# A change to a kernel

A Trainium2 kernel in raw Bass. Each change is traced through the code before it is run; then its result is given, and at the end why.

## The inputs

The reference program's inputs, by name, type and shape:

~~~text
dense_ctx: float32 [2048, 16]
ids: int32 [2048, 39]
tbl_0: float32 [1250, 16]
tbl_1: float32 [1250, 16]
tbl_2: float32 [125000, 16]
tbl_3: float32 [125000, 16]
tbl_4: float32 [12500, 16]
tbl_5: float32 [125000, 16]
tbl_6: float32 [125000, 16]
tbl_7: float32 [125000, 16]
tbl_8: float32 [1250, 16]
tbl_9: float32 [12500, 16]
tbl_10: float32 [12500, 16]
tbl_11: float32 [12500, 16]
tbl_12: float32 [12500, 16]
tbl_13: float32 [12500, 16]
tbl_14: float32 [1000, 16]
tbl_15: float32 [1000, 16]
tbl_16: float32 [125000, 16]
tbl_17: float32 [12500, 16]
tbl_18: float32 [1000, 16]
tbl_19: float32 [1000, 16]
tbl_20: float32 [1250, 16]
tbl_21: float32 [12500, 16]
tbl_22: float32 [1250, 16]
tbl_23: float32 [12500, 16]
tbl_24: float32 [12500, 16]
tbl_25: float32 [1250, 16]
tbl_26: float32 [125000, 16]
tbl_27: float32 [125000, 16]
tbl_28: float32 [1250, 16]
tbl_29: float32 [1250, 16]
tbl_30: float32 [12500, 16]
tbl_31: float32 [12500, 16]
tbl_32: float32 [12500, 16]
tbl_33: float32 [125000, 16]
tbl_34: float32 [125000, 16]
tbl_35: float32 [1250, 16]
tbl_36: float32 [125000, 16]
tbl_37: float32 [1250, 16]
tbl_38: float32 [1250, 16]
W_top1: float32 [272, 512]
b_top1: float32 [512]
W_top2: float32 [512, 256]
b_top2: float32 [256]
W_top3: float32 [256, 1]
L0_rec_w0: float32 [39, 39, 128]
L0_rec_w1: float32 [39, 64, 128]
L0_rec_w2: float32 [39, 64, 128]
L0_rec_b0: float32 [128]
L0_rec_b1: float32 [128]
L0_rec_b2: float32 [128]
~~~

## The kernel

This version passes the check below. Lines that stand in the diff are not repeated here, as marked.

~~~python
import concourse.bass as bass
from concourse import mybir
from contextlib import ExitStack
F32 = mybir.dt.float32
F32R = mybir.dt.float32r
I32 = mybir.dt.int32
ALU = mybir.AluOpType
ACT = mybir.ActivationFunctionType
BATCH, NF, D, S, K1 = 2048, 39, 16, 128, 64
DENSE, H1, H2 = 16, 512, 256
TB = 128
TILES = BATCH // TB
DC = 4
CPT = D // DC
N = DC * TB
R2 = 2 * NF
NO = 3
R0 = NO * NF
# ... lines 19 to 49 stand in the diff
            return ctx.enter_context(nc.sbuf_tensor(name, shape, dt))
        def pb(name, shape):
            return ctx.enter_context(nc.psum_tensor(name, shape, F32))
        def sem(name):
            return ctx.enter_context(nc.semaphore(name))
        ids_sb = sb("ids_sb", [TB, TILES, NF], I32)
        idx = sb("idx", [TB, NF], I32)
# ... lines 57 to 119 stand in the diff
        m2_read = sem("m2_read")
# ... lines 121 to 154 stand in the diff
            for layer in range(3):
                pool.memset(direct[:, layer], 0.0).then_inc(folds, 3)
            pool.memset(ident[:, :], 0.0).then_inc(idx_ready, 1)
            pool.wait_ge(idx_ready, 1)
            pool.affine_select(out=ident[:, :], in_=ident[:, :], compare_op=ALU.not_equal, fill=1.0, base=0,
                               pattern=[[-1, 128]], channel_multiplier=1).then_inc(idx_ready, 1)
            pool.wait_ge(ids_in, 16)
            def settle():
                pool.sem_inc(settled, 1)
            def pick_ids(T):
                settle()
                pool.tensor_copy(idx[:, :], ids_sb[:, bass.ds(T, 1), :].rearrange("p a f -> p (a f)"))\
                    .then_inc(idx_ready, 1)
                pool.wait_ge(idx_ready, T + 3)
                settle()
            def gather(f):
                pool.indirect_dma_start(emb[:, f, :], None, tables[f],
                                        bass.IndirectOffsetOnAxis(ap=idx[:, f:f + 1], axis=0)).then_inc(gathered, 16)
            def split_emb(T):
                pool.wait_ge(gathered, (T + 1) * (16 * NF))
                settle()
                src = emb[:, :, :].rearrange("p f d -> p d f")
                pool.tensor_copy(emb2[:, :, 0, :].bitcast(F32R), src).then_inc(high_done, 1)
                pool.wait_ge(high_done, T + 1)
                pool.tensor_tensor(emb2[:, :, 1, :].bitcast(F32R), src, emb2[:, :, 0, :], ALU.subtract)\
                    .then_inc(emb2_ready, 1)
            def fold(n, layer, T, q):
                rows, col = {0: (slice(0, K1), 0), 1: (slice(K1, S), 0), 2: (slice(0, S), 1)}[layer]
                pool.wait_ge(z_read, Z_CREDIT + n + 1)
                r = direct[rows, layer]
                h = half[rows]
                f = feat[rows, col, bass.ds(T * TB, TB)]
                pool.tensor_tensor(h, r[:, 0:2], r[:, 2:4], ALU.add).then_inc(folds, 1)
                pool.wait_ge(folds, FOLD_CREDIT + 3 * n + 1)
                settle()
                if q == 0:
                    pool.tensor_tensor(f, h[:, 0], h[:, 1], ALU.add).then_inc(folds, 2)
                else:
                    pool.tensor_tensor(f, f, h[:, 0], ALU.add).then_inc(folds, 1)
                    pool.wait_ge(folds, FOLD_CREDIT + 3 * n + 2)
                    settle()
                    pool.tensor_tensor(f, f, h[:, 1], ALU.add).then_inc(folds, 1)
                pool.wait_ge(folds, FOLD_CREDIT + 3 * n + 3)
                settle()
            pick_ids(0)
# ... lines 200 to 298 stand in the diff
                        act.wait_ge(m1_ready, 4 * s + m + 1)
                        if s >= 2:
                            act.wait_ge(m2_ready, 2 * (s - 1))
                        act.activation(h1[:, s % 2, m, :], xb_ps[:, m // 2, m % 2, :], ACT.Relu,
                                       bias=bt1[:, m:m + 1]).then_inc(m1_read, 1)
                if 1 <= s <= BATCH // N:
                    for m in range(H2 // 128):
                        act.wait_ge(m2_ready, 2 * (s - 1) + m + 1)
                        if s >= 3:
                            act.wait_ge(m3_ready, s - 2)
                        act.activation(h2[:, (s - 1) % 2, m, :], z_ps[:, m, :], ACT.Relu,
                                       bias=bt2[:, m:m + 1]).then_inc(m2_read, 1)
                if s >= 2:
                    act.wait_ge(m3_ready, s - 1)
# ... lines 313 to 479 stand in the diff
                    for m in range(H1 // 128):
                        if s:
                            pe.wait_ge(m1_read, 4 * (s - 1) + m + 1)
                        o_ = xb_ps[:, m // 2, m % 2, :]
                        for t in range(2):
                            pe.matmul(o_, wt1[:, t, m * 128:(m + 1) * 128], feat[:, t, cols], start=t == 0, stop=False)
                        if s == 0 and m == 0:
                            pe.wait_ge(dense_in, 16)
                        pe.matmul(o_, wt1d[:, m * 128:(m + 1) * 128], dense[:, cols], start=False, stop=True)\
                            .then_inc(m1_ready, 1)
                if 1 <= s <= BATCH // N:
                    pe.wait_ge(m1_read, 4 * s)
                    for m in range(H2 // 128):
                        if s >= 2:
                            pe.wait_ge(m2_read, 2 * (s - 2) + m + 1)
                        for t in range(H1 // 128):
                            i = pe.matmul(z_ps[:, m, :], wt2[:, t, m * 128:(m + 1) * 128], h1[:, (s - 1) % 2, t, :],
                                          start=t == 0, stop=t == H1 // 128 - 1)
                        i.then_inc(m2_ready, 1)
                if s >= 2:
                    pe.wait_ge(m2_read, 2 * (s - 1))
                    if s >= 3:
                        pe.wait_ge(m3_read, s - 2)
                    for t in range(H2 // 128):
                        i = pe.matmul(aux_ps[0:1, :], wt3[:, t:t + 1], h2[:, (s - 2) % 2, t, :],
                                      start=t == 0, stop=t == H2 // 128 - 1)
                    i.then_inc(m3_ready, 1)
def kernel(**inputs):
    import numpy as np
# ... lines 509 to 541 stand in the diff
        "dense": np.ascontiguousarray(a["dense_ctx"].T),
        "wt1": a["W_top1"], "bt1": np.ascontiguousarray(a["b_top1"].reshape(H1 // 128, 128).T),
# ... lines 544 to 555 stand in the diff
~~~

## The check

Each version is built for the chip and then run in the instruction-level simulator with its race detector on. The run must end, and the outputs must be finite and agree with the reference within bounds. A version can fail by a data race, a semaphore race, a deadlock, NaN or inf, wrong values, a read of memory that it has not written, or a refusal by the build. The simulator fills memory that was never written with NaN and refuses most reads of bytes that still belong to an earlier tile. The race detector takes semaphore waits and drains, with what follows from them, as order. Queue order serves between TensorE's matmuls and transposes, except in the row-tile case below; on another engine it does not order a compute instruction's write after an earlier compute instruction's read, whatever the distance. It also counts as data races, when nothing orders them, two engines on one PSUM bank and 32-partition quadrant, reads included; two matmuls from different row tiles of one tiling mode into one bank and quadrant; and two Pool instructions in which different Q7 cores both read or both write the same 16 partitions, the cores being counted from each operand's start partition. A wait on an engine's compute instruction covers its earlier compute instructions. Most reads of SBUF or PSUM bytes last written under another tensor's name are refused, padding included.

## Change 1, to the kernel above

~~~diff
--- before.py
+++ after.py
@@ -19,31 +19,36 @@
 T0 = 7
 LAST0 = 2 * NF
 T1 = 20
-P1, P0, P2 = 10, 4, 10
-STEPS = P1 + P0 + P2
-L1, L0, L2 = 0, P1, P1 + P0
-SPLIT = set()
+PAIRS = T1 // 2
+PRE = 4
+L1B, L2, STEPS = PAIRS - PRE, PAIRS, 2 * PAIRS
+SPLIT = {0, 1, 2, 4, 5, 6, 7, 8, 10, 11, 12, 13, 15, 16, 17, 18}
 SEL_AHEAD, COPY_AHEAD = 6, 4
-SEL_AHEAD0 = 2
+assert SEL_AHEAD - 2 == PRE == COPY_AHEAD
 RING = 4
-AUX_T, AUX_B = 2, 6
-COPY_T, COPY_B = 6, 9
-RELU0_AT = 17
+XSLOTS = PAIRS + PRE
+TRANSPOSE_AT, X2_AT = 0, 2
+SUM_AT = [3, 5, 7, 9, 11, 12, 14]
+SQUARE_LAG, CONTRACT_LAG = 2, 3
+RELU2_AT, RELU1_AT, RELU0_AT = 3, 9, 19
 SPL = sorted(SPLIT)
-NS = len(SPL)
-PLAIN = [k for k in range(STEPS) if k not in SPLIT and not L0 <= k < L2]
-SELS = P1 + P0
+PLAIN = [k for k in range(STEPS) if k not in SPLIT]
+NS, NS_PRE = len(SPL), sum(L1B <= k < L2 for k in SPL)
 CREDIT = 2
+FOLD_CREDIT = 9
 Z_CREDIT = 1
-FOLD_CREDIT = 9
-def step_no(c, k, last=False):
-    return P0 + STEPS * c + k - (P0 if last and k >= L2 else 0)
-def splits_to(c, k):
-    return NS * c + sum(1 for s in SPL if s <= k)
-def group_no(c, layer, last=False):
-    return 3 * c + {1: 1, 0: 2, 2: 2 if last else 3}[layer]
-PT = dict(step=STEPS * CPT, split=NS * CPT, group=3 * CPT, sel=SELS * CPT, copy=P1 * CPT, aux=2 * CPT)
-def build(nc, ids, tables, sel_d, w0a_d, w0b_d, w1_d, w2_d, b_d, dense_d, wt1_d, bt1_d, wt2_d, bt2_d, wt3_d, out):
+AUX = 1 + T0
+PER = dict(step=STEPS * CPT, split=NS * CPT, group=3 * CPT, sel=PAIRS * CPT, aux=AUX * CPT)
+def step_no(c, k, end=False):
+    return PRE + STEPS * c + k - (PRE if end and k >= L2 else 0)
+def splits_to(c, k, end=False):
+    return NS_PRE + NS * c + sum(s <= k for s in SPL) - (NS_PRE if end and k >= L2 else 0)
+def group_no(c, layer, skipped=0):
+    return 3 * c + {2: 1, 1: 2, 0: 3}[layer] - skipped
+def x_slot(chunk, p):
+    return PRE * (chunk % 2) + p if p < PRE else PRE + p
+def build(nc, ids, tables, sel0_d, sel1_d, inc_d, w0a_d, w0b_d, w1_d, w2_d, b_d, dense_d, wt1_d, bt1_d, wt2_d, bt2_d,
+          wt3_d, out):
     ctx = ExitStack()
     with ctx:
         def sb(name, shape, dt=F32):
@@ -57,63 +62,72 @@
         emb = sb("emb", [TB, NF, D])
         emb2 = sb("emb2", [TB, D, 2, NF])
         x2 = sb("x2", [R2, 2, N], F32R)
-        sel = sb("sel", [R2, T0 + 1 + T1, 128], F32R)
-        base = sb("base", [R0, N])
-        xb = sb("xb", [128, T1, N])
-        xk1 = sb("xk1", [128, N])
+        sel0 = sb("sel0", [R2, T0, R0], F32R)
+        sel1 = sb("sel1", [R2, T1, 128], F32R)
+        sq = sb("sq", [R0, 2, N])
+        xb = sb("xb", [128, XSLOTS, 2, N])
+        xk1 = sb("xk1", [128, 2, N])
         xk2 = sb("xk2", [128, N])
         P = sb("P", [128, RING, 2, N])
-        Ph = sb("Ph", [128, RING if NS else 1, 2, N if NS else 2], F32R)
-        Pl = sb("Pl", [128, RING if NS else 1, 2, N if NS else 2], F32R)
+        Ph = sb("Ph", [128, RING, 2, N], F32R)
+        Pl = sb("Pl", [128, RING, 2, N], F32R)
         w0 = sb("w0", [R0, T0, S])
         wp = sb("wp", [128, len(PLAIN), 2, S])
-        wh = sb("wh", [128, max(NS, 1), 2, S], F32R)
-        wl = sb("wl", [128, max(NS, 1), 2, S], F32R)
+        wh = sb("wh", [128, NS, 2, S], F32R)
+        wl = sb("wl", [128, NS, 2, S], F32R)
         bias = sb("bias", [S, 3])
         direct = sb("direct", [128, 3, DC, TB])
         half = sb("half", [128, 2, TB])
         feat = sb("feat", [128, 2, BATCH])
         ident = sb("ident", [128, 128])
-        wt1 = sb("wt1", [128, 2, H1])
-        wt1d = sb("wt1d", [DENSE, H1])
-        wt2 = sb("wt2", [128, H1 // 128, H2])
         wt3 = sb("wt3", [128, H2 // 128])
         bt1 = sb("bt1", [128, H1 // 128])
         bt2 = sb("bt2", [128, H2 // 128])
-        y_sb = sb("y_sb", [1, BATCH])
-        xflat = xb[:, :, :].rearrange("p t n -> p (t n)")
-        n_sel = (T0 + 1 + T1) * 128
-        sel_st = xflat[0:R2, 0:n_sel].rearrange("p (t m) -> p t m", m=128)
-        w0b_st = xflat[0:R0, n_sel:n_sel + T0 * S].rearrange("p (t m) -> p t m", m=S)
-        o = n_sel + T0 * S
-        w_st = xflat[:, o:o + max(NS, 1) * 2 * S].rearrange("p (q j m) -> p q j m", j=2, m=S)
-        h1 = xb[:, 0:8, :].rearrange("p (u m) n -> p u m n", u=2)
-        h2 = xb[:, 8:12, :].rearrange("p (u m) n -> p u m n", u=2)
-        dense = xb[0:DENSE, 12:16, :].rearrange("p t n -> p (t n)")
+        xflat = xb[:, :, :, :].rearrange("p q j n -> p (q j n)")
+        at = [0]
+        def stage(rows, a, b):
+            at[0] += a * b
+            return xflat[0:rows, at[0] - a * b:at[0]].rearrange("p (a b) -> p a b", b=b)
+        sel0_st, sel1_st, inc = stage(R2, T0, R0), stage(R2, T1, 128), stage(R0, T0, NF)
+        w0a_st, w0b_st = stage(R0, T0, S), stage(R0, T0, S)
+        w_st = stage(128, NS, 2 * S).rearrange("p q (j m) -> p q j m", j=2)
+        xt = xb[:, :, :, :].rearrange("p q j n -> p (q j) n")
+        wt1 = xt[:, 0:2, :]
+        wt1d = xt[0:DENSE, 2, :]
+        wt2 = xt[:, 3:5, :].rearrange("p a (b n) -> p (a b) n", n=H2)
+        h1 = xt[:, 8:16, :].rearrange("p (u m) n -> p u m n", u=2)
+        dense = xt[0:DENSE, 16:20, :].rearrange("p t n -> p (t n)")
+        h2 = xt[:, 20:24, :].rearrange("p (u m) n -> p u m n", u=2)
+        y_sb = xt[0:1, 24:28, :].rearrange("p t n -> p (t n)")
         xb_ps = pb("xb_ps", [128, 2, 2, N])
         z_ps = pb("z_ps", [128, 2, N])
+        z0_ps = pb("z0_ps", [128, N])
         aux_ps = pb("aux_ps", [128, N])
         ids_in = sem("ids_in")
         weights_in = sem("weights_in")
-        weights_act = sem("weights_act")
-        weights_ready = sem("weights_ready")
+        parts_made = sem("parts_made")
+        weights_made = sem("weights_made")
+        incident = sem("incident")
         idx_ready = sem("idx_ready")
         gathered = sem("gathered")
         high_done = sem("high_done")
         emb2_ready = sem("emb2_ready")
+        settled = sem("settled")
         aux_ready = sem("aux_ready")
-        aux_copied = sem("aux_copied")
+        aux_read = sem("aux_read")
         sel_ready = sem("sel_ready")
         xb_copied = sem("xb_copied")
         products = sem("products")
         rounded = sem("rounded")
         low_ready = sem("low_ready")
         steps_done = sem("steps_done")
+        squares_done = sem("squares_done")
         xk1_ready = sem("xk1_ready")
         xk2_ready = sem("xk2_ready")
         z_read = sem("z_read")
         folds = sem("folds")
         dense_in = sem("dense_in")
+        mlp_in = sem("mlp_in")
         m1_ready = sem("m1_ready")
         m1_read = sem("m1_read")
         m2_ready = sem("m2_ready")
@@ -121,34 +135,32 @@
         m3_ready = sem("m3_ready")
         m3_read = sem("m3_read")
         out_done = sem("out_done")
-        settled = sem("settled")
         block = ctx.enter_context(nc.Block())
-        w12 = {1: w1_d, 2: w2_d}
         def dram_pair(k):
-            layer, p = (1, k) if k < L0 else (2, k - L2)
-            return w12[layer][:, 2 * p:2 * p + 2, :]
-        n_loads = 4 + len(PLAIN) + NS + 6
+            if k >= L2:
+                return w2_d[:, 2 * (k - L2):2 * (k - L2) + 2, :]
+            p = (k + PRE) % PAIRS
+            return w1_d[:, 2 * p:2 * p + 2, :]
+        n_loads = 9 + STEPS
+        all_steps = TILES * PER["step"]
         @block.sync
         def _(sp):
             sp.dma_start(ids_sb[:, :, :], ids.rearrange("(t p) f -> p t f", p=TB)).then_inc(ids_in, 16)
-            sp.dma_start(sel_st, sel_d).then_inc(weights_in, 16)
-            sp.dma_start(w0[:, :, :], w0a_d).then_inc(weights_in, 16)
-            sp.dma_start(w0b_st, w0b_d).then_inc(weights_in, 16)
-            sp.dma_start(bias[:, :], b_d).then_inc(weights_in, 16)
+            for dst, src in ((w0a_st, w0a_d), (w0b_st, w0b_d), (inc, inc_d), (sel0_st, sel0_d), (sel1_st, sel1_d),
+                             (bias[:, :], b_d), (wt3[:, :], wt3_d), (bt1[:, :], bt1_d), (bt2[:, :], bt2_d)):
+                sp.dma_start(dst, src).then_inc(weights_in, 16)
             for q, k in enumerate(SPL):
                 sp.dma_start(w_st[:, q], dram_pair(k)).then_inc(weights_in, 16)
             for q, k in enumerate(PLAIN):
                 sp.dma_start(wp[:, q], dram_pair(k)).then_inc(weights_in, 16)
-            sp.dma_start(wt1[:, :, :], wt1_d[0:256, :].rearrange("(t p) n -> p t n", p=128)).then_inc(weights_in, 16)
-            sp.dma_start(wt1d[:, :], wt1_d[256:272, :]).then_inc(weights_in, 16)
-            sp.dma_start(wt2[:, :, :], wt2_d.rearrange("(t p) n -> p t n", p=128)).then_inc(weights_in, 16)
-            sp.dma_start(wt3[:, :], wt3_d).then_inc(weights_in, 16)
-            sp.dma_start(bt1[:, :], bt1_d).then_inc(weights_in, 16)
-            sp.dma_start(bt2[:, :], bt2_d).then_inc(weights_in, 16)
-            sp.wait_ge(products, CREDIT + TILES * PT["step"])
+            sp.wait_ge(products, CREDIT + PRE + all_steps - STEPS)
+            sp.dma_start(wt1, wt1_d[0:256, :].rearrange("(t p) n -> p t n", p=128)).then_inc(mlp_in, 16)
+            sp.dma_start(wt1d, wt1_d[256:272, :]).then_inc(mlp_in, 16)
+            sp.dma_start(wt2, wt2_d.rearrange("(t p) n -> p t n", p=128)).then_inc(mlp_in, 16)
+            sp.wait_ge(products, CREDIT + all_steps - (PAIRS - PRE - 2))
             sp.dma_start(dense, dense_d).then_inc(dense_in, 16)
             sp.wait_ge(m3_read, BATCH // N)
-            sp.dma_start(out.rearrange("(a n) o -> a (n o)", a=1), y_sb[:, :]).then_inc(out_done, 16)
+            sp.dma_start(out.rearrange("(a n) o -> a (n o)", a=1), y_sb).then_inc(out_done, 16)
             sp.wait_ge(out_done, 16)
         @block.gpsimd
         def _(pool):
@@ -200,99 +212,123 @@
             for f in range(NF):
                 gather(f)
             split_emb(0)
-            fold(0, 0, 0, 0)
-            def tile(T, last):
+            for g in range(2):
+                fold(g, 0, 0, g)
+            def tile(T, first=False, last=False):
                 if not last:
                     pool.wait_ge(emb2_ready, T + 1)
                     pick_ids(T + 1)
+                G = T * PER["group"] + 1
                 for c in range(CPT):
-                    end = last and c == CPT - 1
-                    G = T * PT["group"]
-                    fold(G + group_no(c, 1), 1, T, c)
-                    if not end:
-                        fold(G + group_no(c, 0), 0, T + (c + 1) // CPT, (c + 1) % CPT)
-                    if not last and c < 3:
-                        for f in range(13 * c, 13 * c + 13):
+                    skipped = int(last and c == CPT - 1)
+                    if not (first and c == 0):
+                        fold(G + group_no(c, 2, skipped), 2, T - (c == 0), (c - 1) % CPT)
+                    if not last and c < 2:
+                        for f in range(20 * c, min(20 * c + 20, NF)):
                             gather(f)
-                        pool.wait_ge(gathered, 16 * (NF * (T + 1) + 13 * (c + 1)))
-                    if not last and c == 2:
-                        pool.wait_ge(aux_ready, T * PT["aux"] + 2 * c + 3)
+                        pool.wait_ge(gathered, 16 * (NF * (T + 1) + min(20 * c + 20, NF)))
+                    fold(G + group_no(c, 1, skipped), 1, T, c)
+                    if not last and c == 1:
+                        pool.wait_ge(aux_ready, T * PER["aux"] + AUX * (c + 2) + 1)
                         split_emb(T + 1)
-                    fold(G + group_no(c, 2, end), 2, T, c)
-            with pool.Fori(0, TILES - 1) as T:
-                tile(T, False)
-            tile(TILES - 1, True)
+                    if not (last and c >= 2):
+                        fold(G + group_no(c, 0), 0, T + (c + 2) // CPT, (c + 2) % CPT)
+            tile(0, first=True)
+            with pool.Fori(1, TILES - 1) as T:
+                tile(T)
+            tile(TILES - 1, last=True)
+            fold(TILES * PER["group"] - 1, 2, TILES - 1, CPT - 1)
         @block.scalar
         def _(act):
             act.wait_ge(weights_in, 16 * n_loads)
-            act.activation(sel[:, :, :], sel_st, ACT.Copy).then_inc(weights_act, 1)
-            act.activation(y_sb[0:1, 0:1], bias[0:1, 0:1], ACT.Copy).then_inc(z_read, Z_CREDIT)
-            if NS:
-                act.activation(wh[:, :, :, :], w_st, ACT.Copy).then_inc(weights_act, 1)
-            def copy_aux(number, dst, rows):
+            act.activation(sel0[:, :, :], sel0_st, ACT.Copy).then_inc(parts_made, 1)
+            act.activation(sel1[:, :, :], sel1_st, ACT.Copy).then_inc(parts_made, 1)
+            act.activation(wh[:, :, :, :], w_st, ACT.Copy).then_inc(parts_made, 1)
+            act.activation(half[0:1, 0, 0:1], bias[0:1, 0:1], ACT.Copy).then_inc(z_read, Z_CREDIT)
+            def copy_x2(number, slot):
                 act.wait_ge(aux_ready, number + 1)
-                act.activation(dst, aux_ps[0:rows, :], ACT.Copy).then_inc(aux_copied, 1)
-            def copy_xb(T, c, p):
-                act.wait_ge(sel_ready, T * PT["sel"] + P0 + SELS * c + p + 1)
-                act.activation(xb[:, 2 * p:2 * p + 2, :], xb_ps[:, (P0 + SELS * c + p) % 2], ACT.Copy)\
-                    .then_inc(xb_copied, 1)
-            def relu(T, c, layer, last=False):
-                n = group_no(c, layer, last) if c >= 0 else 0
-                end = {1: L0, 0: L2, 2: STEPS}[layer] - 1
-                z = z_ps[:, n % 2]
-                act.wait_ge(steps_done, T * PT["step"] + step_no(c, end, last) + 1 if c >= 0 else P0)
+                act.activation(x2[:, slot, :], aux_ps[0:R2, :], ACT.Copy).then_inc(aux_read, 1)
+            def square(number, t):
+                rows = LAST0 if t == T0 - 1 else R0
+                act.wait_ge(aux_ready, number + 1)
+                act.activation(sq[0:rows, t % 2, :], aux_ps[0:rows, :], ACT.Square).then_inc(aux_read, 1)
+            def copy_xb(T, v, slot):
+                act.wait_ge(sel_ready, T * PER["sel"] + v + 1)
+                act.activation(xb[:, slot], xb_ps[:, v % 2], ACT.Copy).then_inc(xb_copied, 1)
+            def round_(T, s):
+                act.wait_ge(products, T * PER["step"] + s + 1 + CREDIT)
+                act.activation(Ph[:, s % RING], P[:, s % RING], ACT.Copy).then_inc(rounded, 1)
+            def relu(layer, chunk, n, before, z):
                 lo, hi = slice(0, K1), slice(K1, S)
                 b = bias[:, layer:layer + 1]
                 if layer < 2:
-                    xk, ready = ((xk1, xk1_ready), (xk2, xk2_ready))[layer]
+                    xk, ready = ((xk1[:, chunk % 2], xk1_ready), (xk2, xk2_ready))[layer]
                     act.activation(xk[lo, :], z[lo], ACT.Relu, bias=b[lo])
                     act.activation(xk[hi, :], z[lo], ACT.Relu, bias=b[lo]).then_inc(ready, 1)
                 rows_in = slice(0, S) if layer == 2 else hi
                 rows_out = (lo, hi, slice(0, S))[layer]
-                n = T * PT["group"] + n
-                if c >= 0:
-                    act.wait_ge(folds, FOLD_CREDIT + 3 * (n - (2 if layer == 0 or (last and layer == 2) else 3)) + 1)
-                else:
-                    act.wait_ge(folds, FOLD_CREDIT)
+                act.wait_ge(folds, FOLD_CREDIT + (3 * before + 1 if before is not None else 0))
                 act.activation(direct[rows_out, layer].rearrange("p d b -> p (d b)"), z[rows_in], ACT.Relu,
                                bias=b[rows_in]).then_inc(z_read, 1)
-            copy_aux(0, x2[:, 0, :], R2)
-            copy_aux(1, base[:, :], R0)
-            act.wait_ge(weights_ready, 1 + bool(NS))
-            for p in range(COPY_AHEAD):
-                copy_xb(0, 0, p)
-            relu(0, -1, 0)
-            def tile(T, last):
+            act.wait_ge(weights_made, 4)
+            for g in range(2):
+                copy_x2(AUX * g, g)
+                for t in range(T0):
+                    square(AUX * g + 1 + t, t)
+                for v in (0, 1) if g == 0 else range(2, PRE):
+                    copy_xb(0, v, v)
+                act.wait_ge(squares_done, g + 1)
+                relu(0, g, g, g - 1 if g else None, z0_ps)
+            for s in range(PRE):
+                if s < COPY_AHEAD:
+                    copy_xb(0, PRE + s, x_slot(0, PRE + s))
+                if L1B + s in SPLIT:
+                    round_(0, s)
+            def tile(T, first=False, last=False):
+                G = T * PER["group"] + 1
                 for c in range(CPT):
                     end = last and c == CPT - 1
+                    no0 = last and c >= 2
+                    skipped = int(end)
                     for k in range(STEPS):
-                        if end and L0 <= k < L2:
-                            continue
-                        if k + COPY_AHEAD < P1:
-                            p = k + COPY_AHEAD
-                            act.wait_ge(products, T * PT["step"] + step_no(c - 1, L2 + p) + 1 + CREDIT)
-                            copy_xb(T, c, p)
-                        if k + COPY_AHEAD >= STEPS and not end:
-                            p = k + COPY_AHEAD - STEPS
-                            act.wait_ge(products, T * PT["step"] + step_no(c, L2 + p) + 1 + CREDIT)
-                            copy_xb(T, c + 1, p)
-                        if k == COPY_T and not end:
-                            copy_aux(T * PT["aux"] + 2 * c + 2, x2[:, (c + 1) % 2, :], R2)
-                        if k == COPY_B and not end:
-                            copy_aux(T * PT["aux"] + 2 * c + 3, base[:, :], R0)
-                        if k in SPLIT:
-                            s = step_no(c, k, end)
-                            act.wait_ge(products, T * PT["step"] + s + 1 + CREDIT)
-                            act.activation(Ph[:, s % RING], P[:, s % RING], ACT.Copy).then_inc(rounded, 1)
-                        if k == L0 - 1:
-                            relu(T, c, 1, end)
-                        if k == RELU0_AT and not end:
-                            relu(T, c, 0)
-                        if k == STEPS - 1:
-                            relu(T, c, 2, end)
-            with act.Fori(0, TILES - 1) as T:
-                tile(T, False)
-            tile(TILES - 1, True)
+                        v = k + COPY_AHEAD
+                        if v < PAIRS and not (end and v >= L1B):
+                            if v < L1B:
+                                act.wait_ge(products, T * PER["step"] + step_no(c - 1, L2 + PRE + v) + 1 + CREDIT)
+                                copy_xb(T, PRE + PAIRS * c + v, x_slot(c, PRE + v))
+                            else:
+                                copy_xb(T, PRE + PAIRS * c + v, x_slot(c + 1, v - L1B))
+                        if v >= STEPS and not end:
+                            v -= STEPS
+                            act.wait_ge(products, T * PER["step"] + step_no(c, L2 + PRE + v) + 1 + CREDIT)
+                            copy_xb(T, PRE + PAIRS * (c + 1) + v, x_slot(c + 1, PRE + v))
+                        aux = T * PER["aux"] + AUX * (c + 2)
+                        if k == X2_AT and not no0:
+                            copy_x2(aux, c % 2)
+                        if k - SQUARE_LAG in SUM_AT and not no0:
+                            t = SUM_AT.index(k - SQUARE_LAG)
+                            square(aux + 1 + t, t)
+                        if k == RELU2_AT and not (first and c == 0):
+                            act.wait_ge(steps_done, T * PER["step"] + step_no(c - 1, STEPS - 1) + 1)
+                            n = G + group_no(c, 2, skipped)
+                            relu(2, c - 1, n, None if first and c == 1 else n - 3 + skipped, z_ps[:, (c - 1) % 2])
+                        if k == RELU1_AT:
+                            act.wait_ge(steps_done, T * PER["step"] + step_no(c, L1B - 1) + 1)
+                            n = G + group_no(c, 1, skipped)
+                            relu(1, c, n, None if first and c == 0 else n - 3 + skipped, z_ps[:, c % 2])
+                        if k in SPLIT and not (end and L1B <= k < L2):
+                            round_(T, step_no(c, k, end))
+                        if k == RELU0_AT and not no0:
+                            act.wait_ge(squares_done, T * CPT + c + 3)
+                            n = G + group_no(c, 0)
+                            relu(0, c + 2, n, n - (2 if first and c == 0 else 3), z0_ps)
+            tile(0, first=True)
+            with act.Fori(1, TILES - 1) as T:
+                tile(T)
+            tile(TILES - 1, last=True)
+            act.wait_ge(steps_done, all_steps)
+            n = TILES * PER["group"] - 1
+            relu(2, CPT - 1, n, n - 2, z_ps[:, (CPT - 1) % 2])
             for s in range(BATCH // N + 2):
                 if s < BATCH // N:
                     for m in range(H1 // 128):
@@ -313,167 +349,180 @@
                     act.activation(y_sb[0:1, (s - 2) * N:(s - 1) * N], aux_ps[0:1, :], ACT.Copy).then_inc(m3_read, 1)
         @block.vector
         def _(dve):
-            dve.memset(half[:, 0, 0:1], 0.0).then_inc(products, CREDIT)
+            dve.memset(half[:, 1, 0:1], 0.0).then_inc(products, CREDIT)
             dve.wait_ge(weights_in, 16 * n_loads)
-            dve.tensor_tensor(w0[:, :, :], w0[:, :, :], w0b_st, ALU.add).then_inc(weights_ready, 1)
-            if NS:
-                dve.wait_ge(weights_act, 2)
-                dve.tensor_tensor(wl[:, :, :, :], w_st, wh[:, :, :, :], ALU.subtract).then_inc(weights_ready, 1)
-            def product(s, T, k, c):
-                out_ = P[:, s % RING]
-                if k < L0:
-                    dve.wait_ge(xb_copied, T * PT["copy"] + P1 * c + k + 1)
-                    a, b, rows = xb[:, 2 * k:2 * k + 2, :], xk1, 128
-                elif k < L2:
-                    j = k - L0
-                    if c < 0:
-                        dve.wait_ge(sel_ready, j + 1)
-                        a = xb_ps[:, j % 2]
-                    else:
-                        dve.wait_ge(sel_ready, T * PT["sel"] + P0 + SELS * c + P1 + j + 1)
-                        a = xb_ps[:, (P0 + SELS * c + P1 + j) % 2]
-                    b, rows = base, R0
-                else:
-                    a, b, rows = xb[:, 2 * (k - L2):2 * (k - L2) + 2, :], xk2, 128
-                n = 2
-                if k == L2 - 1:
-                    rows, n = LAST0, 1
-                dve.tensor_tensor(out_[0:rows, 0:n], a[0:rows, 0:n],
-                                  b[0:rows, :].unsqueeze(1).broadcast_to([rows, n, N]), ALU.mult)\
+            dve.tensor_tensor(w0a_st, w0a_st, w0b_st, ALU.add).then_inc(weights_made, 1)
+            dve.wait_ge(weights_made, 1)
+            dve.tensor_scalar(w0[:, :, :], w0a_st, 0.5, None, ALU.mult).then_inc(weights_made, 1)
+            dve.wait_ge(parts_made, 3)
+            dve.tensor_tensor(wl[:, :, :, :], w_st, wh[:, :, :, :], ALU.subtract).then_inc(weights_made, 1)
+            dve.wait_ge(incident, 1)
+            dve.wait_ge(weights_made, 2)
+            dve.scalar_tensor_tensor(out=w0[0:NF, 0, :], in0=aux_ps[0:NF, 0:S], scalar=-0.5, in1=w0a_st[0:NF, 0, :],
+                                     op0=ALU.mult, op1=ALU.add).then_inc(weights_made, 1)
+            def product(T, s, slot, xk):
+                dve.tensor_tensor(P[:, s % RING], xb[:, slot], xk.unsqueeze(1).broadcast_to([128, 2, N]), ALU.mult)\
                     .then_inc(products, 1)
-            dve.wait_ge(aux_copied, 2)
-            for j in range(P0):
-                product(j, 0, L0 + j, -1)
-            def tile(T, last):
+            def low(T, s, count):
+                dve.wait_ge(rounded, T * PER["split"] + count)
+                dve.tensor_tensor(Pl[:, s % RING], P[:, s % RING], Ph[:, s % RING], ALU.subtract)\
+                    .then_inc(low_ready, 1)
+            dve.wait_ge(xk1_ready, 1)
+            for s in range(PRE):
+                dve.wait_ge(xb_copied, s + 1)
+                product(0, s, s, xk1[:, 0])
+                if s and L1B + s - 1 in SPLIT:
+                    low(0, s - 1, sum(L1B <= q < L1B + s for q in SPL))
+            if L2 - 1 in SPLIT:
+                low(0, PRE - 1, NS_PRE)
+            def tile(T, last=False):
                 for c in range(CPT):
                     end = last and c == CPT - 1
+                    waiting = None
                     for k in range(STEPS):
-                        if end and L0 <= k < L2:
+                        if end and L1B <= k < L2:
                             continue
                         s = step_no(c, k, end)
-                        if k == L1:
-                            dve.wait_ge(xk1_ready, T * CPT + c + 1)
-                        if k == L0:
-                            dve.wait_ge(aux_copied, T * PT["aux"] + 2 * c + 4)
+                        if k == L1B:
+                            dve.wait_ge(xk1_ready, T * CPT + c + 2)
                         if k == L2:
                             dve.wait_ge(xk2_ready, T * CPT + c + 1)
-                        dve.wait_ge(steps_done, T * PT["step"] + s - RING + 1)
-                        product(s, T, k, c)
-                        if k - 1 in SPLIT:
-                            r = s - 1
-                            dve.wait_ge(rounded, T * PT["split"] + splits_to(c, k - 1))
-                            dve.tensor_tensor(Pl[:, r % RING], P[:, r % RING], Ph[:, r % RING], ALU.subtract)\
-                                .then_inc(low_ready, 1)
+                        if k < L2:
+                            dve.wait_ge(xb_copied, T * PER["sel"] + PRE + PAIRS * c + k + 1)
+                        dve.wait_ge(steps_done, T * PER["step"] + s - RING + 1)
+                        if k < L1B:
+                            product(T, s, x_slot(c, PRE + k), xk1[:, c % 2])
+                        elif k < L2:
+                            product(T, s, x_slot(c + 1, k - L1B), xk1[:, (c + 1) % 2])
+                        else:
+                            product(T, s, x_slot(c, k - L2), xk2[:, :])
+                        if waiting:
+                            low(T, *waiting)
+                        waiting = (s, splits_to(c, k, end)) if k in SPLIT else None
+                    if waiting:
+                        low(T, *waiting)
             with dve.Fori(0, TILES - 1) as T:
-                tile(T, False)
-            tile(TILES - 1, True)
+                tile(T)
+            tile(TILES - 1, last=True)
         @block.tensor
         def _(pe):
-            def select(number, which, tiles, rows, wait):
-                if wait:
-                    pe.wait_ge(*wait)
-                for j, t in enumerate(tiles):
-                    m = pe.matmul(xb_ps[0:rows, number % 2, j, :], sel[:, t, 0:rows], which, start=True, stop=True)
-                m.then_inc(sel_ready, 1)
-            def tiles0(j):
-                return [2 * j, 2 * j + 1] if j < P0 - 1 else [2 * j]
-            def transposes(c, quarter):
+            def transposes(quarter):
                 for d in range(DC):
                     m = pe.transpose(aux_ps[0:R2, d * TB:(d + 1) * TB],
                                      emb2[:, quarter * DC + d, :, :].rearrange("p a f -> p (a f)"), ident[:, :])
                 m.then_inc(aux_ready, 1)
-            def base_rows(slot):
-                pe.matmul(aux_ps[0:R0, :], sel[:, T0, 0:R0], x2[:, slot, :], start=True, stop=True)\
+            def sums(t, slot):
+                rows = LAST0 if t == T0 - 1 else R0
+                pe.matmul(aux_ps[0:rows, :], sel0[:, t, 0:rows], x2[:, slot, :], start=True, stop=True)\
                     .then_inc(aux_ready, 1)
-            def contract0(s, j, z):
-                for i, t in enumerate(tiles0(j)):
-                    rows = LAST0 if t == T0 - 1 else R0
-                    m = pe.matmul(z, w0[0:rows, t, :], P[0:rows, s % RING, i, :], start=t == 0, stop=t == T0 - 1)
+            def contract0(t):
+                rows = LAST0 if t == T0 - 1 else R0
+                m = pe.matmul(z0_ps[:, :], w0[0:rows, t, :], sq[0:rows, t % 2, :], start=t == 0, stop=t == T0 - 1)
+                if t == T0 - 1:
+                    m.then_inc(squares_done, 1)
+            def select(v, p, slot):
+                for j in range(2):
+                    m = pe.matmul(xb_ps[:, v % 2, j, :], sel1[:, 2 * p + j, :], x2[:, slot, :], start=True, stop=True)
+                m.then_inc(sel_ready, 1)
+            def contract(T, s, k, count, z, start, stop):
+                if k not in SPLIT:
+                    pe.wait_ge(products, T * PER["step"] + s + 1 + CREDIT)
+                    for j in range(2):
+                        m = pe.matmul(z, wp[:, PLAIN.index(k), j, :], P[:, s % RING, j, :], start=start and j == 0,
+                                      stop=stop and j == 1)
+                else:
+                    q = SPL.index(k)
+                    pe.wait_ge(rounded, T * PER["split"] + count)
+                    for j in range(2):
+                        for i, w in enumerate((wh, wl)):
+                            pe.matmul(z, w[:, q, j, :], Ph[:, s % RING, j, :], start=start and i + j == 0, stop=False)
+                    pe.wait_ge(low_ready, T * PER["split"] + count)
+                    for j in range(2):
+                        m = pe.matmul(z, wh[:, q, j, :], Pl[:, s % RING, j, :], start=False, stop=stop and j == 1)
                 m.then_inc(steps_done, 1)
+            pe.wait_ge(weights_in, 16 * n_loads)
+            pe.wait_ge(weights_made, 1)
+            for t in range(T0):
+                m = pe.matmul(aux_ps[0:NF, 0:S], inc[:, t, :], w0a_st[:, t, :], start=t == 0, stop=t == T0 - 1)
+            m.then_inc(incident, 1)
+            pe.wait_ge(weights_made, 4)
+            pe.wait_ge(parts_made, 2)
             pe.wait_ge(idx_ready, 2)
             pe.wait_ge(emb2_ready, 1)
-            transposes(-1, 0)
-            pe.wait_ge(weights_act, 1 + bool(NS))
-            pe.wait_ge(weights_ready, 1 + bool(NS))
-            pe.wait_ge(weights_in, 16 * n_loads)
-            pe.wait_ge(aux_copied, 1)
-            base_rows(0)
-            for j in range(P0):
-                if j < 2:
-                    select(j, x2[:, 0, :], tiles0(j), R0, None)
-            for j in range(P0):
-                pe.wait_ge(products, CREDIT + j + 1)
-                contract0(j, j, z_ps[:, 0, :])
-                if j + 2 < P0:
-                    select(j + 2, x2[:, 0, :], tiles0(j + 2), R0, None)
-            for p in range(SEL_AHEAD):
-                wait = (products, CREDIT + p + 3) if p < 2 else (xb_copied, p - 1)
-                select(P0 + p, x2[:, 0, :], [T0 + 1 + 2 * p, T0 + 2 + 2 * p], 128, wait)
-            def tile(T, last):
+            for g in range(2):
+                if g:
+                    pe.wait_ge(aux_read, AUX * g)
+                transposes(g)
+                for t in range(T0):
+                    pe.wait_ge(aux_read, AUX * g + 1 + t)
+                    sums(t, g)
+                    if t:
+                        if t == 1:
+                            pe.wait_ge(z_read, Z_CREDIT + g)
+                        contract0(t - 1)
+                pe.wait_ge(aux_read, AUX * (g + 1))
+                contract0(T0 - 1)
+                for v in (0, 1) if g == 0 else range(2, PRE):
+                    if v >= 2:
+                        pe.wait_ge(xb_copied, v - 1)
+                    select(v, v, 0)
+            for s in range(-2, PRE):
+                v = s + SEL_AHEAD
+                pe.wait_ge(xb_copied, v - 1)
+                select(v, v, 0)
+                if s >= 0:
+                    contract(0, s, L1B + s, sum(L1B <= q <= L1B + s for q in SPL), z_ps[:, 0, :], s == 0, False)
+            def tile(T, first=False, last=False):
+                G = T * PER["group"] + 1
                 for c in range(CPT):
                     end = last and c == CPT - 1
-                    def select1(cc, p):
-                        if p < 2:
-                            wait = (products, T * PT["step"] + step_no(cc - 1, L0 + P0 - 2 + p) + 1 + CREDIT)
-                        else:
-                            wait = (xb_copied, T * PT["copy"] + P1 * cc + p - 1)
-                        select(P0 + SELS * cc + p, x2[:, cc % 2, :], [T0 + 1 + 2 * p, T0 + 2 + 2 * p], 128, wait)
+                    no0 = last and c >= 2
+                    skipped = int(end)
+                    z = z_ps[:, c % 2, :]
                     for k in range(STEPS):
-                        if end and L0 <= k < L2:
+                        v = k + SEL_AHEAD
+                        cv = c
+                        if v >= STEPS:
+                            v, cv = v - STEPS, c + 1
+                        if v < PAIRS and not (end and (cv > c or v >= L1B)):
+                            n = PRE + PAIRS * cv + v
+                            pe.wait_ge(xb_copied, T * PER["sel"] + n - 1)
+                            if v < L1B:
+                                select(n, PRE + v, cv % 2)
+                            else:
+                                select(n, v - L1B, (cv + 1) % 2)
+                        aux = T * PER["aux"] + AUX * (c + 2)
+                        if k == TRANSPOSE_AT and not no0:
+                            pe.wait_ge(emb2_ready, T + 1 + (c + 2) // CPT)
+                            pe.wait_ge(aux_read, aux)
+                            transposes((c + 2) % CPT)
+                        if k - CONTRACT_LAG in SUM_AT and not no0:
+                            t = SUM_AT.index(k - CONTRACT_LAG)
+                            if t == 0:
+                                n = G + group_no(c - 1, 0) if not (first and c == 0) else 1
+                                pe.wait_ge(z_read, Z_CREDIT + n + 1)
+                            pe.wait_ge(aux_read, aux + 2 + t)
+                            contract0(t)
+                        if k in SUM_AT and not no0:
+                            t = SUM_AT.index(k)
+                            pe.wait_ge(aux_read, aux + 1 + t)
+                            sums(t, c % 2)
+                        if end and L1B <= k < L2:
                             continue
-                        if k + SEL_AHEAD < P1:
-                            select1(c, k + SEL_AHEAD)
-                        if k + SEL_AHEAD >= STEPS and not end:
-                            select1(c + 1, k + SEL_AHEAD - STEPS)
-                        if L0 <= k + SEL_AHEAD0 < L2 and not end:
-                            j = k + SEL_AHEAD0 - L0
-                            if j < 2:
-                                wait = (xb_copied, T * PT["copy"] + P1 * c + P1 - 1 + j)
-                            else:
-                                wait = (products, T * PT["step"] + step_no(c, L0 + j - 2) + 1 + CREDIT)
-                            select(P0 + SELS * c + P1 + j, x2[:, (c + 1) % 2, :], tiles0(j), R0, wait)
-                        if k == AUX_T and not end:
-                            pe.wait_ge(emb2_ready, T + 1 + (c + 1) // CPT)
-                            pe.wait_ge(aux_copied, T * PT["aux"] + 2 * c + 2)
-                            transposes(c, (c + 1) % CPT)
-                        if k == AUX_B and not end:
-                            pe.wait_ge(aux_copied, T * PT["aux"] + 2 * c + 3)
-                            base_rows((c + 1) % 2)
-                        layer = 1 if k < L0 else 0 if k < L2 else 2
-                        n = group_no(c, layer, end)
-                        z = z_ps[:, n % 2, :]
-                        s = step_no(c, k, end)
-                        first = k in (L1, L0, L2)
-                        if first:
-                            pe.wait_ge(z_read, Z_CREDIT + T * PT["group"] + n - 1)
-                        if layer == 0:
-                            pe.wait_ge(products, T * PT["step"] + s + 1 + CREDIT)
-                            contract0(s, k - L0, z)
-                            continue
-                        final = k in (L0 - 1, STEPS - 1)
-                        if k not in SPLIT:
-                            pe.wait_ge(products, T * PT["step"] + s + 1 + CREDIT)
-                            for j in range(2):
-                                m = pe.matmul(z, wp[:, PLAIN.index(k), j, :], P[:, s % RING, j, :],
-                                              start=first and j == 0, stop=final and j == 1)
-                        else:
-                            q = SPL.index(k)
-                            pe.wait_ge(rounded, T * PT["split"] + splits_to(c, k))
-                            for j in range(2):
-                                for i, w in enumerate((wh, wl)):
-                                    pe.matmul(z, w[:, q, j, :], Ph[:, s % RING, j, :],
-                                              start=first and i + j == 0, stop=False)
-                            pe.wait_ge(low_ready, T * PT["split"] + splits_to(c, k))
-                            for j in range(2):
-                                m = pe.matmul(z, wh[:, q, j, :], Pl[:, s % RING, j, :], start=False,
-                                              stop=final and j == 1)
-                        m.then_inc(steps_done, 1)
-            with pe.Fori(0, TILES - 1) as T:
-                tile(T, False)
-            tile(TILES - 1, True)
-            groups = TILES * PT["group"]
+                        if k == L1B and not (first and c == 0):
+                            pe.wait_ge(z_read, Z_CREDIT + G + group_no(c, 2) + 1)
+                        if k == L2:
+                            pe.wait_ge(z_read, Z_CREDIT + G + group_no(c, 1, skipped) + 1)
+                        contract(T, step_no(c, k, end), k, splits_to(c, k, end),
+                                 z_ps[:, (c + 1) % 2, :] if L1B <= k < L2 else z, k in (L1B, L2), k in (L1B - 1, STEPS - 1))
+            tile(0, first=True)
+            with pe.Fori(1, TILES - 1) as T:
+                tile(T)
+            tile(TILES - 1, last=True)
+            groups = TILES * PER["group"]
             pe.wait_ge(z_read, Z_CREDIT + groups)
             pe.wait_ge(folds, FOLD_CREDIT + 3 * groups)
+            pe.wait_ge(mlp_in, 3 * 16)
             for s in range(BATCH // N + 2):
                 if s < BATCH // N:
                     cols = slice(s * N, (s + 1) * N)
@@ -509,33 +558,36 @@
     import concourse.bacc as bacc
     from concourse.bass_utils import run_bass_kernel_spmd
     a = {k: np.ascontiguousarray(v) for k, v in inputs.items()}
-    sel = np.zeros((2, NF, T0 + 1 + T1, 128), np.float32)
-    for t in range(T0 + 1):
-        for r in range(NO):
-            offset = NO * t + r if t < T0 else 0
-            for i in range(NF):
-                sel[:, (i + offset) % NF, t, r * NF + i] = 1
-    for t in range(T1):
-        for j in range(2):
-            sel[:, min(2 * t + j, NF - 1), T0 + 1 + t, j * K1:(j + 1) * K1] = 1
+    i = np.arange(NF)
+    sel0 = np.zeros((2, NF, T0, NO, NF), np.float32)
+    inc = np.zeros((NO, NF, T0, NF), np.float32)
+    sel1 = np.zeros((2, NF, T1, 2, K1), np.float32)
     w = a["L0_rec_w0"]
     w0a = np.zeros((NO, NF, T0, S), w.dtype)
     w0b = np.zeros((NO, NF, T0, S), w.dtype)
-    i = np.arange(NF)
     for t in range(T0):
         for r in range(NO):
             offset = NO * t + r
-            if offset <= NF // 2:
-                w0a[r, :, t] = w[i, (i + offset) % NF]
-                if offset:
-                    w0b[r, :, t] = w[(i + offset) % NF, i]
+            if offset > NF // 2:
+                continue
+            j = (i + offset) % NF
+            sel0[:, i, t, r, i] = 1
+            sel0[:, j, t, r, i] = 1
+            w0a[r, :, t] = w[i, j]
+            if offset:
+                w0b[r, :, t] = w[j, i]
+                inc[r, i, t, i] = 1
+                inc[r, i, t, j] = 1
+    for t in range(T1):
+        for j in range(2):
+            sel1[:, min(2 * t + j, NF - 1), t, j] = 1
     def tiled(w):
         p = np.zeros((2 * T1, K1, S), w.dtype)
         p[:NF] = w
         return np.ascontiguousarray(p.reshape(T1, 2 * K1, S).transpose(1, 0, 2))
     arrays = {
         "ids": a["ids"],
-        "sel": sel.reshape(R2, T0 + 1 + T1, 128),
+        "sel0": sel0.reshape(R2, T0, R0), "sel1": sel1.reshape(R2, T1, 128), "inc": inc.reshape(R0, T0, NF),
         "w0a": w0a.reshape(R0, T0, S), "w0b": w0b.reshape(R0, T0, S),
         "w1": tiled(a["L0_rec_w1"]), "w2": tiled(a["L0_rec_w2"]),
         "b": np.ascontiguousarray(np.stack([a["L0_rec_b0"], a["L0_rec_b1"], a["L0_rec_b2"]], axis=1)),
@@ -544,12 +596,12 @@
         "wt2": a["W_top2"], "bt2": np.ascontiguousarray(a["b_top2"].reshape(H2 // 128, 128).T),
         "wt3": np.ascontiguousarray(a["W_top3"].reshape(H2 // 128, 128).T),
     }
+    names = list(arrays)
     for f in range(NF):
         arrays[f"tbl_{f}"] = a[f"tbl_{f}"]
     nc = bacc.Bacc("TRN2", target_bir_lowering=False, num_devices=1)
     ap = {k: nc.dram_tensor(f"{k}_in", v.shape, mybir.dt.from_np(v.dtype), kind="ExternalInput").ap()
           for k, v in arrays.items()}
     out = nc.dram_tensor("y_out", (BATCH, 1), F32, kind="ExternalOutput").ap()
-    build(nc, ap["ids"], [ap[f"tbl_{f}"] for f in range(NF)], ap["sel"], ap["w0a"], ap["w0b"], ap["w1"], ap["w2"],
-          ap["b"], ap["dense"], ap["wt1"], ap["bt1"], ap["wt2"], ap["bt2"], ap["wt3"], out)
+    build(nc, ap["ids"], [ap[f"tbl_{f}"] for f in range(NF)], *[ap[k] for k in names[1:]], out)
     return run_bass_kernel_spmd(nc, [{f"{k}_in": v for k, v in arrays.items()}], core_ids=[0]).results[0]["y_out"]
~~~

### Trace

1. The diff, hunk by hunk.
- Constants: PAIRS=10, PRE=4, L1B=6, L2=10, STEPS=20, 16 split steps, new `group_no`, `step_no`, `x_slot`.
- Tensors: `sel0`, `sel1`, `sq`, 14-slot `xb`, two-slot `xk1`, full-size `Ph`/`Pl`/`wh`/`wl`, new `z0_ps`. Weights are staged in `xb`, and the MLP tensors now live there.
- Semaphores: `parts_made`, `weights_made`, `incident`, `squares_done`, `aux_read`, `mlp_in`.
- SP: 9 + 20 loads, then late MLP and dense loads.
- Pool: two prologue folds, a new fold order, gathers in two batches.
- ACT: square, rounding and relu are reordered.
- DVE: builds `w0` and runs the product/low pipeline.
- PE: sums, contraction, selection.
- Host: new `sel0`, `sel1` and `inc` arrays.

2. Does it fit? SBUF bytes per partition:
- ids 2496, idx 156, emb 2496, emb2 4992, x2 4096, sel0 3276, sel1 10240, sq 4096: 31848.
- xb 57344, xk1 4096, xk2 2048, P 16384, Ph+Pl 32768: running total 144488.
- w0 3584, wp 4096, wh+wl 32768, bias 12, direct 6144, half 1024, feat 16384, ident 512, small tensors 32: total 209044.
The Trainium skill leaves about 208 KiB, so about 3,800 remain. PSUM takes 4+2+1+1 = 8 banks. Both fit.

3. Load count: the tuple has 9 entries, SPL 16 and PLAIN 4, so 29 increments of 16 meet `n_loads = 9 + STEPS`. Staging needs 819+2560+273+896+896+4096 = 9540 floats against 14336 in `xflat`. In bounds.

4. Is staging overwritten early? `copy_xb(0, 0, 0)` writes slot 0, where `sel0_st` was. ACT's own reads raise `parts_made` to 3, and DVE waits for 3 before its subtract. PE reads `inc` and `w0a_st`, then raises `incident`, for which DVE waits. DVE's `scalar_tensor_tensor` brings `weights_made` to 4, and `act.wait_ge(weights_made, 4)` stands before the copies. That wait orders all of these reads, ACT's own included.

5. Layer 0 arithmetic: (xi+xj)² carries 2·xi·xj plus both squares. `w0` holds half of w_ij+w_ji, and row i of tile 0 subtracts 0.5 times the incidence sum. At offset 0 `sel0` is 1 once, giving xi², and the `scalar_tensor_tensor` keeps full w_ii. Tile 6 has offsets 18 and 19, hence 78 rows = LAST0. The values agree. The operands are one PSUM and one SBUF input on DVE, which is legal, and `weights_made >= 2` orders the rewrite of `w0`.

6. Prologue on `aux_ps`: PE transposes only after `weights_made >= 4`, so after DVE's read of that bank. `aux_read` counts 1 after x2 and one per square. `sums(t)` waits 8g+1+t, and the transposes for g=1 wait 8. `contract0(0)` at t=1 waits `z_read >= 1 + g`: the credit gives 1, and the g=0 relu gives 2. For selection, v=2 waits `xb_copied >= 1`, which the g=0 copies supply. The prologue progresses.

7. Credit writes: ACT writes `half[0:1, 0, 0:1]` and DVE writes `half[:, 1, 0:1]`. Pool's first fold waits for `z_read >= 2`. That relu follows `squares_done`, PE's `weights_made` wait and thereby DVE's memset. Ordered.

8. Group numbering. The prologue uses `fold(g, 0, 0, g)`, numbers 0 and 1. The fold waits are `z_read >= Z_CREDIT + n + 1`, i.e. 2 and 3. The increments are 1 for credit, then 2 and 3 from the two relus. These match.

9. Which number does the third group get? In tile 0, chunk 0, layer 2 is skipped by `if not (first and c == 0)`, so layer 1 is the third group, index 2 by count. The code has `G = T * PER["group"] + 1` = 1, and `group_no(0, 1, 0)` = 0 + 2 = 2, so n = 3. Could the extra one be a reserved number for the skipped layer 2? Then something would have to raise `z_read` and `folds` for it. The ACT call `relu(2, ...)` carries the same skip, and `first` adds no increment anywhere.

10. Pool at that fold: it waits `z_read >= 1 + 3 + 1` = 5. Next in the same fold would come `folds >= 9 + 3*3 + 1` = 19. The actual folds count is 9 from the memsets (3×3), plus 6 from two folds, plus 1 from its own first add = 16. Only Pool's memsets and folds raise `folds` in the printed lines. So even if `z_read` reached 5, Pool would stop at 16 against 19.

11. PE in tile 0, chunk 0: at k=6 the first `contract0(0)` uses n=1 and waits for 3, which is met. At k=6 the layer 1 wait is skipped by `first`. At k=L2=10 it waits `z_read >= Z_CREDIT + G + group_no(0, 1, 0) + 1` = 1+1+2+1 = 5.

12. Can ACT supply the fifth? Its z_read increments are credit 1, prologue 2 and relu1 at k=9, in total 4. relu1's fold wait is `folds >= 9`, already met, and its `steps_done` wait is 4+5+1 = 10, reached by PE's k=5. The next increment is relu0 at k=19. Before it, ACT's `round_` at k=10 may pass on DVE's product, since `xk2_ready` is 1. But relu0 waits `squares_done >= 3`, and the third comes from `contract0(6)` at k = 14+3 = 17, behind PE's k=10 wait. So PE waits for 5, ACT needs PE, and `z_read` stays at 4. This closes into a cycle.

13. Does a middle trip confirm the offset? Real indices are 0, 1, then layer 1 = 2, layer 0 = 3, chunk 1 layer 2 = 4. `group_no` alone gives 2, 3, 4, and with the extra one 3, 4, 5. At the end, tile 15 chunk 3 layer 1 gets 181+11-1 = 191, while the final layer 2 call also uses 16*12-1 = 191. Two groups share a number, so the added one is not a consistent convention.

14. Remaining places: the late `mlp_in` and dense loads sit behind product counts not reached after the stall. Host `sel1` maps index 39 to row 38 with zero weight, harmless. Nothing before the stall was found unordered.

15. Forecast: build and prologue go through. Then, in the first tile, PE waits at k=10 and Pool at its third fold for `z_read` 5 while the count rests at 4. This holds on every schedule, so the run stops without end.

Verdict before the run: it deadlocks (chance of passing: 2 in 100).

### Result

The version deadlocked.

~~~text
DeadlockException: Deadlock detected!
simulate(): machine quiescent with 11 timeline(s) still parked — deadlock:
  Core 0: PE waits for ACT, ACT waits for PE.
  The program has branches, so an instruction said to be still to come may never run.
  Core 0: PE is stuck at I-3821 (EventSemaphore, just before kernel.py:438): z_read (Sem121) is 4 and must be >= 5. ACT I-1163 (Activation, kernel.py:271) would add 1, but comes 18 instructions after I-1132, where ACT is stuck; 32 more instructions would add to it.
  Core 0: ACT is stuck at I-1132 (Activation, kernel.py:254): aux_ready (Sem110) is 21 and must be >= 22. PE I-3830 (Matmult, kernel.py:416) would add 1, but comes 7 instructions after I-3821, where PE is stuck; 74 more instructions would add to it.
  Core 0: SP is stuck at I-83 (DMACopy, kernel.py:157): products (Sem114) is 20 and must be >= 1266. DVE I-2561 (TensorTensor, kernel.py:364) adds 1 on each pass of its loop, and DVE is stuck in that loop at I-2698; 155 more instructions would add to it.
~~~

## Trying a fix

Steps 9 to 12 found this: `group_no` and the `+ 1` in `G` count one group twice. PE waits at k=10 for `z_read` 5 against 4. ACT stops earlier than `relu0`, at the square needing `aux_ready` 22. Lowering the `group_no` offsets mends Pool, ACT and PE together.

~~~diff
--- before.py
+++ after.py
@@ -45,5 +45,5 @@
     return NS_PRE + NS * c + sum(s <= k for s in SPL) - (NS_PRE if end and k >= L2 else 0)
 def group_no(c, layer, skipped=0):
-    return 3 * c + {2: 1, 1: 2, 0: 3}[layer] - skipped
+    return 3 * c + {2: 0, 1: 1, 0: 2}[layer] - skipped
 def x_slot(chunk, p):
     return PRE * (chunk % 2) + p if p < PRE else PRE + p
~~~

With `G` kept, tile 0 gets 2, 3, then 4, 5, 6, as the relus come; the last chunk gets 189 and 190, and the closing fold 191, so 192 groups match PE's final waits. The distances n - 3, n - 2 and `skipped` still name the previous group of the same layer. The first stall hid the loops, the slot reuse in `xb` and the late MLP loads; recounting them showed no second fault, though wrong values remain possible. Chance of passing: 88 in 100.

The patched version deadlocked.

~~~text
DeadlockException: Deadlock detected!
simulate(): machine quiescent with 21 timeline(s) still parked — deadlock:
  core 0 I-2428: parked on SemWait { wait: SyncWait { sync_type: semaphore, id: 117, ant_name: Some("steps_done"), wait_mode: sem_ge_imm, wait_value: Some(1270), wait_reg: None }, receive_overhead_ns: 8 }
  core 0 I-2429: parked on DeviceAcquire { device: Engine { engine: Activation, component: WAIT_STAGE }, role: OTHER, parts: DeviceParts { mask: 65535, mode: 0 } }
  core 0 I-2431: parked on DeviceAcquire { device: Engine { engine: Activation, component: WAIT_STAGE }, role: OTHER, parts: DeviceParts { mask: 65535, mode: 0 } }
  core 0 I-2433: parked on DeviceAcquire { device: Engine { engine: Activation, component: WAIT_STAGE }, role: OTHER, parts: DeviceParts { mask: 65535, mode: 0 } }
[cut]
~~~

### A second try, on top of the first

The first fault is gone: the stall is now in the last chunk, so another fault shows that it hid. The message is cut and prints only ACT lines. `steps_done` 1270 is the wait of `relu1` at k=9, 1200 + step_no(3, 5) + 1 = 1200 + 69 + 1. PE's step k=5 is split, so it needs `low_ready`. DVE defers `low` by one product, held in `waiting`. With `end` true, k=6 to 9 leave by `continue` before `if waiting`, and at k=10 DVE waits for `xk2_ready` 64, which only this `relu1` raises. So DVE needs ACT, ACT needs PE and PE needs DVE. The repair has to emit the pending `low` before that wait. Doing it in the skip branch keeps every other chunk's order. At other chunks k=9 and k=19 are not in `SPLIT`, so nothing hangs over.

~~~diff
--- before.py
+++ after.py
@@ -382,4 +382,7 @@
                     for k in range(STEPS):
                         if end and L1B <= k < L2:
+                            if waiting:
+                                low(T, *waiting)
+                            waiting = None
                             continue
                         s = step_no(c, k, end)
~~~

DVE now does the low part of k=5 at the skipped k=6, after ACT's rounding of the same step, which waits only on that product. PE reaches 1270, `relu1` raises `xk2_ready`, and k=10 follows. The order and number of `low_ready` increments stay the same, and `splits_to` already drops the three skipped splits. The final relu, folds and the MLP have not run yet and may hide a race or wrong values, though their slots and counts were recounted. Chance of passing: 87 in 100.

The patched version passed the check.

The pass confirms both parts: the run of the first patch showed `group_no` moving the stall to the last chunk, and the second patch let that chunk, the final folds and the MLP finish. It was not run on a chip. The first forecast's "recounting them showed no second fault" was false: that deadlock was there. The patch cures both faults, adds no wait and gives up no overlap or part of the change.

## Why change 1 failed

A `z_read` wait must ask for a count that the relus before it can supply, so a group's number has to equal its place in the order. This comes from the code. Before the change one prologue group, number 0, was followed by `group_no` 1 for layer 1, with no extra one in `G`, so numbers and order agreed.

The second rule is that work deferred to the next step must be issued before a wait whose fulfilment depends on it. `low` is issued only after the next product, and in the last chunk that product stands behind the `xk2_ready` wait. Before the change `SPLIT` was empty, so no low part was ever pending there.

A chip would hang too: the counts are the program's own.

The trace in hindsight. Steps 9 to 12 decided the first fault, and the message bears out their `z_read` count and the PE and ACT cycle. It also places ACT more exactly than step 12, which followed only the `squares_done` wait of relu0: ACT parks earlier, at k = 13, in `square` with t = 4. SP's figure agrees with step 14: 2 + 4 + 1280 - 20 = 1266. The message does not list Pool. By the code Pool stops at its third fold on the `z_read` wait, with `folds` at 15, so the later stop that step 10 describes (16 against 19) is not reached in this run. The trace did not walk DVE's pending low part through the skipped steps of the last chunk, where the second deadlock lay; the patched version passed only once that was mended too.

To carry over. When a software pipeline is renumbered and its first chunk skips a group, number the groups by hand from the prologue into the first chunk and compare each wait with the increments that exist. Where the last chunk skips steps, check also that work deferred to the next step is issued before the wait that depends on it.
